# A change to a kernel

A Trainium2 kernel in raw Bass. Each change is traced through the code before it is run; then its result is given, and at the end why.

## The inputs

The reference program's inputs, by name, type and shape:

~~~text
x: float32 [8, 512, 256]
itok_B_0_8: int32 [8]
condB_tauraws: float32 [8]
cond_256: float32 [8, 64]
condB_bn2: float32 [8]
cond_1024: float32 [8, 256]
L0_cond_W1: float32 [10, 256, 64]
L0_cond_b1: float32 [10, 64]
L0_cond_W2: float32 [10, 64, 256]
L0_cond_b2: float32 [10, 256]
L0_cond_gamma: float32 [10, 256]
L0_cond_beta: float32 [10, 256]
L0_ffn_Wg: float32 [8, 256]
L0_ffn_W1: float32 [8, 256, 1024]
L0_ffn_b1: float32 [8, 1024]
L0_ffn_W2: float32 [8, 1024, 256]
L0_ffn_b2: float32 [8, 256]
L1_cond_tau_ctx: float32 []
L1_cond_Wg: float32 [256, 512]
L1_cond_bg: float32 [256]
L1_cond_Wn1: float32 [64, 256]
L1_cond_bn1: float32 [64]
L1_cond_Wsoma: float32 [256, 256]
L1_cond_bsoma: float32 [256]
L1_cond_Wtemp: float32 [256, 256]
L1_cond_btemp: float32 [256]
L1_cond_Wout: float32 [256, 256]
L1_cond_gamma: float32 [256]
L1_cond_beta: float32 [256]
L1_ffn_router_w: float32 [64, 256]
L1_ffn_w_gate: float32 [64, 256, 192]
L1_ffn_w_up: float32 [64, 256, 192]
L1_ffn_w_down: float32 [64, 192, 256]
L1_ffn_ws_gate_up: float32 [256, 384]
L1_ffn_ws_down: float32 [192, 256]
~~~

## The kernel

This version passes the check below. Parts that the changes do not touch are left out, as marked.

~~~python
from contextlib import ExitStack
import concourse.bass as bass
from concourse import mybir
F32 = mybir.dt.float32
F32R = mybir.dt.float32r
BF16 = mybir.dt.bfloat16
I32 = mybir.dt.int32
U32 = mybir.dt.uint32
ALU = mybir.AluOpType
ACT = mybir.ActivationFunctionType
AX = mybir.AxisListType
P = 128
B, S, H = 8, 512, 256
TOK = B * S
CT = H // P
TT = S // P
LANGS, AD = 10, 64
E0, K0, FF0 = 8, 128, 1024
FT0 = FF0 // P
D = 8
# ... lines 21 to 23 left out
NT = TOK // P
# ... lines 25 to 27 left out
def level(m, per=1):
    return (m + 1 + CREDIT) * per
def wait_moved(eng, sem, m, per):
    if not isinstance(m, int) or m >= 0:
        eng.wait_ge(sem, (m + 1) * per)
def settle(eng, tally):
    eng.sem_inc(tally, 1)
def build(nc, t):
# ... lines 36 to 39 left out
    def sem(name, per=1):
        s = ctx.enter_context(nc.semaphore(name))
        if per:
            credited.append((s, per))
        return s
    out = t["out"]
    x_rows = t["x"].rearrange("b s h -> (b s) h")
    n0_rows = nc.dram_tensor("n0_rows", (TOK, H), F32, kind="Internal").ap()
# ... lines 48 to 50 left out
    with ctx:
        ident = sb("ident", [P, P])
# ... lines 53 to 56 left out
        before = sb("before", [NT, NT], BF16)
        mhalf = sb("mhalf", [P, TT])
        rowbase = sb("rowbase", [P, 1], I32)
        rowbase_f = sb("rowbase_f", [P, 1])
        zeros = sb("zeros", [P, TOK // 4 * H // P])
        wg0 = sb("wg0", [P, CT, E0])
        gam0 = sb("gam0", [P, B, CT])
        bet0 = sb("bet0", [P, B, CT])
# ... lines 65 to 95 left out
        w1s = sb("w1s", [P, CT * FF0])
        w2s = sb("w2s", [P, FT0 * H])
        w1_hi, w1_lo, w2_hi, w2_lo = zip(*(
            [sb(f"{n}{p}", [P, CT * FF0], F32R) for n in ("w1_hi", "w1_lo", "w2_hi", "w2_lo")] for p in range(2)))
        b2r = [sb(f"b2r{p}", [P, H]) for p in range(2)]
        idxT = sb("idxT", [P, B, E0], I32)
        gateT = sb("gateT", [P, B, E0])
# ... lines 103 to 105 left out
        w1c = [sb(f"w1c{p}", [P, CT, AD]) for p in range(2)]
        w2c = [sb(f"w2c{p}", [AD + 1, H]) for p in range(2)]
        b1c = [sb(f"b1c{p}", [AD, 1]) for p in range(2)]
        xT = sb("xT", [P, CT, S])
        hT = sb("hT", [AD + 1, S])
# ... lines 111 to 115 left out
        nrm = [sb(f"nrm{p}", [P, TT, H]) for p in range(2)]
        yT = sb("yT", [P, CT, S])
        lg0 = sb("lg0", [P, B, TT, E0])
        red0 = sb("red0", [P, B * TT])
        prob = sb("prob", [P, TT, B * E0])
        ranks = sb("ranks", [B * E0, S])
        gval = sb("gval", [B * E0, K0])
        gidx = sb("gidx", [B * E0, K0], U32)
        gidx_f = sb("gidx_f", [B * E0, K0])
# ... lines 125 to 200 left out
            return bank[:, n:n + 2, :].rearrange("p k (j c) -> p (k j) c", c=H)
        FR = FF1 - P
        LAST = slice(P - FR, P)
        assert FR == P - FR
        loaded0 = sem("loaded0", 0)
        loaded1 = sem("loaded1", 0)
# ... lines 207 to 212 stand in the diff
        prep1a = sem("prep1a", 0)
        N_CONST0 = 2
        a_in = [sem(f"a_in{p}", 16 * 7) for p in range(2)]
        a_stored = [sem(f"a_stored{p}", 16) for p in range(2)]
        a_xTm, a_xT, a_hm, a_h, a_ad, a_y, a_mv, a_rstd, a_nrm, a_nT, a_yT, a_lgm, a_lg = (
            sem("a_" + n) for n in ("xTm", "xT", "hm", "h", "ad", "y", "mv", "rstd", "nrm", "nT", "yT", "lgm", "lg"))
        k_sub, k_exp, k_prob, k_pT, k_sel, k_idx, k_tab = (
            sem("k_" + n, 0) for n in ("sub", "exp", "prob", "pT", "sel", "idx", "tab"))
        b_w1, b_w2 = sem("b_w1", 16), sem("b_w2", 32)
        b_w1h, b_w1l, b_w2h, b_w2l = sem("b_w1h"), sem("b_w1l"), sem("b_w2h"), sem("b_w2l")
        b_hi, b_lo, b_xraw = sem("b_hi"), sem("b_lo"), sem("b_xraw")
        b_got = [sem(f"b_got{p}", 0) for p in range(2)]
        b_put = [sem(f"b_put{p}", 0) for p in range(2)]
        b_take, b_place, e_gi, e_pi = sem("b_take"), sem("b_place"), sem("e_gi"), sem("e_pi")
        b_T, b_exT, b_hm, b_h, b_o, b_oa, b_out = (
            sem("b_" + n) for n in ("T", "exT", "hm", "h", "o", "oa", "out"))
        c_r1, c_r2, c_sp2 = sem("c_r1"), sem("c_r2"), sem("c_sp2")
        c_m8, c_t8, c_sp, c_cut, c_scan = (sem("c_" + n) for n in ("m8", "t8", "sp", "cut", "scan"))
        c_in = [sem(f"c_in{p}", 16) for p in range(2)]
        c_xr, c_zst, c_ost = sem("c_xr", 16), sem("c_zst", 16), sem("c_ost", 16)
        (c_Tm, c_x1T, c_ctx, c_wgm, c_wgt, c_gat, c_h1m, c_h1, c_som, c_so, c_mm, c_md, c_u, c_acc,
         c_tem, c_gt, c_pr, c_om, c_mv, c_rs, c_no, c_zm, c_zT, c_lgm, c_neg, c_ex, c_top, c_zr,
         c_bm, c_bt, c_hsB, c_am, c_at, c_hsA, c_dm, c_fin) = (
            sem("c_" + n) for n in (
# ... lines 237 to 239 left out
        e_w = [sem(f"e_w{i}", 32) for i in range(4)]
        e_got = [sem(f"e_got{i}", 0) for i in range(4)]
        e_put = [sem(f"e_put{p}", 0) for p in range(2)]
        e_sum = sem("e_sum", 0)
        (e_ms, e_R, e_Rc, e_B, e_S, e_G, e_slot, e_T, e_xT, e_gu, e_sg, e_h, e_d, e_ys) = (
            sem("e_" + n) for n in ("ms", "R", "Rc", "B", "S", "G", "slot", "T", "xT", "gu", "sg", "h", "d", "ys"))
        block = ctx.enter_context(nc.Block())
        def prev(h, p):
# ... lines 248 to 260 stand in the diff
            with eng.Fori(1, n - 2) as k:
                group(k, True, False, False)
            group(n - 2, False, False, False)
            group(n - 1, False, False, True)
        def ffn(eng, group):
            group(0, False)
            with eng.Fori(1, E0 // 2 - 1) as g:
                group(g, False)
            group(E0 // 2 - 1, True)
        def ahead(work, b, p, d, front, middle):
# ... lines 271 to 273 left out
            elif front:
                work(b + 1, 1 - p, d + 2 - D)
        def conditioning(eng, first, step):
            first()
            step(0, 0, True, True, True, False, False)
            step(0, 1, True, True, True, True, False)
            with eng.Fori(1, B // 2 - 1) as i:
                step(i, 0, True, True, True, True, True)
                step(i, 1, True, True, True, True, True)
            step(B // 2 - 1, 0, False, True, True, True, True)
            step(B // 2 - 1, 1, False, False, True, True, True)
            step(B // 2, 0, False, False, False, True, True)
            step(B // 2, 1, False, False, False, False, True)
        @block.sync
        def _(sp):
            def a_load(h, p):
                b = 2 * h + p
                sp.wait_ge(a_y, level(b - 2))
                settle(sp, tally)
                lang = sp.value_load(t["ids"][0:1, bass.ds(b, 1)], min_val=0, max_val=LANGS - 1)
                sp.dma_start(xt[p][:, :, :], x_rows[bass.ds(b * S, S), :].rearrange("(t p) c -> p t c", p=P)).then_inc(a_in[p], 16)
                sp.dma_start(w1c[p][:, :, :], t["aW1"].rearrange("l (c p) a -> l p c a", p=P)[bass.ds(lang, 1), :, :, :].rearrange("l p c a -> (l p) c a")).then_inc(a_in[p], 16)
                sp.dma_start(w2c[p][0:AD, :], t["aW2"][bass.ds(lang, 1), :, :].rearrange("l a c -> (l a) c")).then_inc(a_in[p], 16)
                sp.dma_start(w2c[p][AD:AD + 1, :], t["ab2"][bass.ds(lang, 1), :]).then_inc(a_in[p], 16)
# ... lines 298 to 311 stand in the diff
                    sp.wait_ge(b_w1l, level(e - 1))
                    sp.dma_start(w1s[:, :].rearrange("p (c f) -> p c f", c=CT), t["fW1"].rearrange("e (c p) f -> e p c f", p=P)[bass.ds(e, 1), :, :, :].rearrange("e p c f -> (e p) c f")).then_inc(b_w1, 16)
                    sp.wait_ge(b_w2l, level(e - 1))
                    sp.wait_ge(b_oa, level(2 * (e - 2) + 1))
                    sp.dma_start(w2s[:, :].rearrange("p (f c) -> p f c", c=H), t["fW2"].rearrange("e (f p) c -> e p f c", p=P)[bass.ds(e, 1), :, :, :].rearrange("e p f c -> (e p) f c")).then_inc(b_w2, 16)
                    sp.dma_start(b2r[q][:, :], t["fb2"][bass.ds(e, 1), :].to_broadcast([P, H])).then_inc(b_w2, 16)
            ffn(sp, b_load)
            wait_moved(sp, b_put[0], E0 - 1, 64)
            def c_load(h, p):
                b = 2 * h + p
                sp.wait_ge(c_Tm, level(b - 2))
                sp.dma_start(x1t[p][:, :, :], x1_rows[bass.ds(b * S, S), :].rearrange("(t p) c -> p t c", p=P)).then_inc(c_in[p], 16)
# ... lines 324 to 326 left out
            def c_step(h, p, load, front, middle, gate, share):
# ... lines 328 to 330 left out
                if isinstance(b, int) and b == 1:
                    wait_moved(sp, b_put[1], E0 - 1, 64)
                if share:
                    q = b - 2
                    sp.wait_ge(c_fin, level(q - 1))
                    sp.dma_start(xr[:, :, :], x1_rows[bass.ds(q * S, S), :].rearrange("(t p) c -> p t c", p=P)).then_inc(c_xr, 16)
                    sp.wait_ge(c_zr, level(q))
                    sp.dma_start(z_rows[bass.ds(q * S, S), :].rearrange("(t p) c -> p t c", p=P), zrow[:, :, :]).then_inc(c_zst, 16)
                    sp.wait_ge(c_fin, level(q))
                    sp.dma_start(out[bass.ds(q * S, S), :].rearrange("(t p) c -> p t c", p=P), ost[:, :, :]).then_inc(c_ost, 16)
            conditioning(sp, c_first, c_step)
            def e_load(k):
                for i in range(4):
                    e = 4 * k + i
                    sp.wait_ge(e_d, level(e - 4))
                    sp.dma_start(wex[i][:, :], t["mwp"][bass.ds(e, 1), :, :].rearrange("e p w -> (e p) w")).then_inc(e_w[i], 16)
                    sp.dma_start(wdb[i][LAST, :], t["mwd"][bass.ds(e, 1), :, :].rearrange("e f c -> (e f) c")).then_inc(e_w[i], 16)
            with sp.Fori(0, E1 // 4) as k:
                e_load(k)
            sp.wait_ge(e_sum, 16)
        @block.gpsimd
        def _(pool):
# ... lines 353 to 362 stand in the diff
            G.memset(before[:, :], 1.0)
            pool.drain()
# ... lines 365 to 372 stand in the diff
            G.iota(iota_p[:, :], [[0, 1]], base=0, channel_multiplier=1, allow_small_or_imprecise_dtypes=True)
            pool.drain()
            G.iota(dummy_row[:, :], [[0, 1]], base=TOK, channel_multiplier=1, allow_small_or_imprecise_dtypes=True)
            pool.drain()
            G.iota(rowbase[:, :], [[0, 1]], base=0, channel_multiplier=S // E0)
            pool.drain()
# ... lines 379 to 387 stand in the diff
            pool.drain()
            G.affine_select(out=before[:, :], in_=before[:, :], compare_op=ALU.is_ge, fill=0.0, base=-1,
                            pattern=[[1, NT]], channel_multiplier=-1)
            for part in range(3):
                pool.drain()
                G.affine_select(out=spread[:, :, :], in_=spread[:, :, :], compare_op=ALU.not_equal, fill=1.0,
                                base=-32 * part, pattern=[[-1, D], [0, P]], channel_multiplier=1)
            pool.drain().then_inc(consts, 1)
            def a_pow(h, p):
                b = 2 * h + p
                pool.wait_ge(a_mv, level(b))
                pool.wait_ge(a_nrm, level(b - 2))
                settle(pool, tally)
                G.tensor_scalar(veps[:, :], mv[p][:, :, 1], EPS, None, ALU.add)
                pool.drain()
                G.tensor_tensor(rstd[p][:, :], veps[:, :], mhalf[:, :], ALU.pow).then_inc(a_rstd, 1)
                pool.drain()
            with pool.Fori(0, B // 2) as i:
# ... lines 406 to 409 left out
            for p in range(2):
                pool.wait_ge(a_stored[p], level(B // 2 - 1, 16))
            def b_gather(g, r):
# ... lines 413 to 415 left out
                G.tensor_copy(take[p][:, :], idxT[:, 4 * p:4 * p + 4, bass.ds(e, 1)].rearrange("p b e -> p (b e)")).then_inc(b_take, 1)
                pool.wait_ge(b_take, level(s))
                settle(pool, tally)
                for j in range(4):
                    G.indirect_dma_start(xg0[p][:, j, :], None, n0_rows[:, :],
                                         bass.IndirectOffsetOnAxis(ap=take[p][:, j:j + 1], axis=0)).then_inc(b_got[p], 16)
            def b_scatter(g, r):
# ... lines 423 to 426 left out
                G.tensor_copy(put[p][:, :], idxT[:, 4 * p:4 * p + 4, bass.ds(e, 1)].rearrange("p b e -> p (b e)")).then_inc(b_place, 1)
                pool.wait_ge(b_place, level(s))
                settle(pool, tally)
                for j in range(4):
                    G.indirect_dma_start(x1_rows[:, :], bass.IndirectOffsetOnAxis(ap=put[p][:, j:j + 1], axis=0),
                                         ob[p][:, j, :], None, compute_op=ALU.add).then_inc(b_put[p], 16)
            def rstd_of(q):
# ... lines 434 to 436 left out
                G.tensor_scalar(veps1[:, :], mv1[:, :, 1], 4 * EPS, None, ALU.add)
                pool.drain()
                G.tensor_tensor(rstd1[:, :], veps1[:, :], mhalf[:, :], ALU.pow).then_inc(c_rs, 1)
            def first_rest(n, pn):
                pool.wait_ge(c_sp, level(n))
                G.tensor_tensor(rest[:, :], m8[:, :], parts[pn][:, :], ALU.subtract).then_inc(c_r1, 1)
            def second_rest(n, pn):
# ... lines 444 to 446 left out
                G.tensor_tensor(rest[64:MR, :], rest[64:MR, :], parts[pn][64:MR, :], ALU.subtract).then_inc(c_r2, 1)
                pool.drain()
            def drive_of(b, p, d):
# ... lines 450 to 452 left out
                G.tensor_tensor(drive[d % 4][:, :, :], gated2[p][:, :, :],
                                md[d % 2][:, :].unsqueeze(1).to_broadcast([P, CT, S]), ALU.mult).then_inc(c_u, 1)
            def b_group(g, last):
                for r in range(4):
                    if r < 2:
                        b_gather(g, r + 2)
                    elif not last:
                        b_gather(g + 1, r - 2)
                    if last and r == 3:
# ... lines 462 to 467 left out
            def step(h, p, load, front, middle, gate, share):
                b = 2 * h + p
                for d in range(D):
                    ahead(drive_of, b, p, d, front, middle)
                    if d == 2 and front:
                        first_rest(b + 1, 1 - p)
                    if d == 3 and front:
# ... lines 475 to 482 left out
            pool.wait_ge(c_zst, level(B - 1, 16))
            pool.wait_ge(c_ost, level(B - 1, 16))
            def e_gather(k, i):
# ... lines 486 to 489 left out
                G.tensor_copy(gi[i][:, :], slots[:, bass.ds(e, 1)]).then_inc(e_gi, 1)
                pool.wait_ge(e_gi, level(e))
                settle(pool, tally)
                G.indirect_dma_start(xg1[i][:, :], None, z_rows[:, :],
                                     bass.IndirectOffsetOnAxis(ap=gi[i][:, :], axis=0)).then_inc(e_got[i], 16)
            def e_scatter(k, i):
# ... lines 496 to 498 left out
                G.tensor_copy(pi[i][:, :], slots[:, bass.ds(e, 1)]).then_inc(e_pi, 1)
                pool.wait_ge(e_pi, level(e))
                settle(pool, tally)
                G.indirect_dma_start((out, odd_rows)[i % 2][:, :], bass.IndirectOffsetOnAxis(ap=pi[i][:, :], axis=0),
                                     ys[i][:, :], None, compute_op=ALU.add).then_inc(e_put[i % 2], 16)
            def e_group(k, prepare, first, last):
                for i in range(4):
                    if i < 1:
                        e_gather(k, i + 3)
                    elif not last:
# ... lines 509 to 511 left out
                    elif not first:
# ... lines 513 to 519 left out
                wait_moved(pool, e_put[p], E1 // 2 - 1, 16)
            pool.dma_start(out[0:TOK, :].rearrange("(a r) c -> a (r c)", a=P),
                           odd_rows[0:TOK, :].rearrange("(a r) c -> a (r c)", a=P),
                           accum_op=ALU.add, max_dma_last_dim=8192).then_inc(e_sum, 16)
        @block.scalar
        def _(act):
# ... lines 526 to 536 stand in the diff
            def a_back(h, p):
                b = 2 * h + p
                act.wait_ge(a_nT, level(b))
                act.wait_ge(a_lgm, level(b - 1))
                settle(act, tally)
                for c in range(CT):
# ... lines 543 to 552 stand in the diff
            for n in range(4):
# ... lines 554 to 559 stand in the diff
                    (wsoma[:, :, :], t["cWsomaT"].rearrange("(c p) e -> p c e", p=P)),
                    (wtemp[:, :, :], t["cWtempT"].rearrange("(c p) e -> p c e", p=P)),
                    (wout[:, :, :], t["cWoutT"].rearrange("(c p) e -> p c e", p=P)),
                    (wn1[:, :, :], t["cWn1T"].rearrange("(c p) e -> p c e", p=P)),
                    (wn2[:, :], t["cWn2T"]),
                    (router[:, :, :], t["routerT"].rearrange("(c p) e -> p c e", p=P)),
# ... lines 566 to 581 left out
                    (blend[:, :, :], t["blendT"].rearrange("(c p) d -> p c d", p=P))):
                act.dma_start(dst, src).then_inc(loaded1, 16)
                n += 1
            assert n == N_LOADED1
            for first in (True, False):
                src, dst, came, split = ((w1s, w1_hi, b_w1, b_w1h) if first else (w2s, w2_hi, b_w2, b_w2h))
# ... lines 588 to 595 stand in the diff
                                               (w2s, w2_hi, b_w2, b_w2h, b_o))
                if n == 0:
                    act.wait_ge(came, level(e, 16 if first else 32))
                    act.wait_ge(used, level(8 * (2 * (e - 2) + 1) + 7) if first else level(2 * (e - 2) + 1))
                o = A.activation(dst[q][:, n * WC:(n + 1) * WC], src[:, n * WC:(n + 1) * WC], ACT.Copy)
                o.then_inc(split, 1)
            def b_group(g, last):
                for r in range(4):
                    s, e, p, q = 4 * g + r, 2 * g + (r >> 1), r & 1, r >> 1
                    act.wait_ge(b_o, level(s - 1))
                    for f in range(FT0 + 1):
                        if f < FT0:
# ... lines 608 to 610 left out
                            A.activation(h1_raw[f % 4][:, :], bank[:, 2 + f % 4, :], ACT.Gelu_apprx_tanh,
                                         bias=b1_0[:, bass.ds(e, 1), f]).then_inc(b_h, 1)
                        if f:
                            act.wait_ge(b_h, level(8 * s + f - 1))
                            A.activation(h1_hi[:, f - 1, :], h1_raw[(f - 1) % 4][:, :], ACT.Copy).then_inc(b_hi, 1)
                    if not (last and q == 1):
# ... lines 617 to 620 left out
            A.activation(alpha[:, :], tau[:, :], ACT.Exp)
            A.activation(blend[:, :, :], blend[:, :, :], ACT.Exp)
            act.drain().then_inc(prep1, 1)
            def mod(b, p, d):
                act.wait_ge(c_mm, level(D * b + d))
                act.wait_ge(c_u, level(D * b + d - 2))
                A.activation(md[d % 2][:, :], bank[:, 6 + d % 2, :], ACT.Copy).then_inc(c_md, 1)
            def x1T_out(n):
# ... lines 629 to 631 left out
                A.activation(x1T[:, :, :], two(4), ACT.Copy).then_inc(c_x1T, 1)
            def wg_out(n):
                act.wait_ge(c_wgm, level(n))
                act.wait_ge(c_gat, level(n - 1))
                for c in range(CT):
                    o = A.activation(wgt[:, c, :], bank[:, 2 + c, :], ACT.Tanh, bias=bg_h[:, c:c + 1], scale=0.5)
                o.then_inc(c_wgt, 1)
            def h1_out(n):
                act.wait_ge(c_h1m, level(n))
                act.wait_ge(c_m8, level(n - 1))
                A.activation(h1T[:, :], bank[0:HN, 4, :], ACT.Gelu, bias=bn1[:, :]).then_inc(c_h1, 1)
            def t8_out(n, pn):
                act.wait_ge(c_m8, level(n))
                act.wait_ge(c_cut, level(n - 1))
                A.activation(t8[:, :], bank[0:MR, 4, :], ACT.Tanh, bias=bn2_h[:, :], scale=0.5).then_inc(c_t8, 1)
                act.drain()
                A.activation(m8[:, :], t8[:, :], ACT.Copy, bias=2.0)
                act.drain()
                act.wait_ge(c_mm, level(D * (n - 2) + D - 1))
                A.activation(parts[pn][:, :], m8[:, :], ACT.Copy).then_inc(c_sp, 1)
            def second_part(n, pn):
                act.wait_ge(c_r1, level(n))
                A.activation(parts[pn][32:64, :], rest[32:64, :], ACT.Copy)
                A.activation(parts[pn][64:MR, :], rest[64:MR, :], ACT.Copy).then_inc(c_sp2, 1)
            def third_part(n, pn):
                act.wait_ge(c_r2, level(n))
                A.activation(parts[pn][64:MR, :], rest[64:MR, :], ACT.Copy).then_inc(c_cut, 1)
            def soma_out(n, pn):
                act.wait_ge(c_som, level(n))
                act.wait_ge(c_pr, level(n - 2))
                for c in range(CT):
                    o = A.activation(soma[pn][:, c, :], bank[:, 2 + c, :], ACT.Gelu, bias=bsoma[:, c:c + 1])
                o.then_inc(c_so, 1)
            def gate_out(q):
                act.wait_ge(c_tem, level(q))
                act.wait_ge(c_pr, level(q - 1))
                for c in range(CT):
                    o = A.activation(gt[:, c, :], bank[:, 4 + c, :], ACT.Tanh, bias=btemp_h[:, c:c + 1], scale=0.5)
                o.then_inc(c_gt, 1)
            def z_out(q):
                act.wait_ge(c_zm, level(q))
                act.wait_ge(c_am, level(q - 1))
                for c in range(CT):
                    o = A.activation(zT[:, c, :], bank[:, c, :], ACT.Identity, bias=bet1[:, c:c + 1],
                                     scale=gam1[:, c:c + 1])
                o.then_inc(c_zT, 1)
            def shared_b_out(q):
                act.wait_ge(c_bm, level(q))
                act.wait_ge(c_hsB, level(q - 1))
                A.activation(sgB[:, :], bank[0:FR, 2, :], ACT.Tanh, scale=0.5).then_inc(c_bt, 1)
            def exponentials(q):
                act.wait_ge(c_neg, level(q))
                act.wait_ge(c_zr, level(q - 1))
                A.activation(ex[:, :, :], neg[:, :, :], ACT.Exp).then_inc(c_ex, 1)
            def shared_out(q):
                act.wait_ge(c_am, level(q))
                A.activation(sgA[:, :], bank[:, 2, :], ACT.Tanh, scale=0.5).then_inc(c_at, 1)
            def step(h, p, load, front, middle, gate, share):
                b = 2 * h + p
                for d in range(D):
                    ahead(mod, b, p, d, front, middle)
                    if d == 0 and front:
# ... lines 694 to 699 left out
                    if d == 2 and front:
                        t8_out(b + 1, 1 - p)
                    if d == 3 and front:
                        second_part(b + 1, 1 - p)
                    if d == 4 and front:
                        wg_out(b + 1)
                        third_part(b + 1, 1 - p)
                    if d == 6 and front:
# ... lines 708 to 726 left out
            def silu(k, i):
# ... lines 728 to 730 left out
                A.activation(sg1[i % 2][:, 0, :], bank[:, 4 + i % 2, 0:P], ACT.Silu)
                A.activation(sg1[i % 2][LAST, 1, :], bank[0:FR, 4 + i % 2, P:2 * P], ACT.Silu).then_inc(e_sg, 1)
            def weigh(k, i):
# ... lines 734 to 736 left out
                A.activation(ys[i][:, :], bank[:, 6 + i % 2, 0:H], ACT.Copy, scale=share[i][:, :]).then_inc(e_ys, 1)
            def e_group(k, prepare, first, last):
                for i in range(4):
                    silu(k, i)
                    if i:
                        weigh(k, i - 1)
                    elif not first:
                        weigh(k - 1, 3)
            experts(act, e_group)
            weigh(E1 // 4 - 1, 3)
# ... lines 747 to 756 stand in the diff
                V.tensor_tensor(y[p][:, :, :], rows4(3), xt[p][:, :, :], ALU.add).then_inc(a_y, 1)
                dve.drain()
                for j in range(TT):
                    V.bn_stats(stat[:, j, :], y[p][:, j, :])
                dve.drain()
                for j in range(TT):
                    o = V.bn_aggr(mv[p][:, j, :], stat[:, j, :])
                dve.drain().then_inc(a_mv, 1)
            def a_norm(h, p):
                b = 2 * h + p
                dve.wait_ge(a_rstd, level(b))
                dve.wait_ge(a_stored[p], level(h - 1, 16))
                dve.wait_ge(a_nT, level(b - 2))
                for j in range(TT):
                    o = V.tensor_scalar(nrm[p][:, j, :], y[p][:, j, :], mv[p][:, j, 0:1], rstd[p][:, j:j + 1],
                                        ALU.subtract, ALU.mult)
                o.then_inc(a_nrm, 1)
            def a_logits(h, p):
# ... lines 775 to 793 stand in the diff
            V.tensor_reduce(red0[:, :], lgf, AX.X, ALU.max)
            dve.drain()
            V.tensor_tensor(lgf, lgf, rd, ALU.subtract)
            dve.drain().then_inc(k_sub, 1)
            dve.wait_ge(k_exp, 1)
            V.tensor_reduce(red0[:, :], lgf, AX.X, ALU.add)
            dve.drain()
            V.reciprocal(red0[:, :], red0[:, :])
            dve.drain()
            for j in range(TT):
                V.tensor_tensor(prob[:, j, :].rearrange("p (b e) -> p b e", e=E0), lg0[:, :, j, :],
                                red0[:, :].rearrange("p (b t) -> p b t", t=TT)[:, :, j].unsqueeze(2).to_broadcast([P, B, E0]),
                                ALU.mult)
            dve.drain().then_inc(k_prob, 1)
# ... lines 808 to 820 stand in the diff
            dve.drain()
            V.tensor_scalar(gidx_f[:, :], gidx_f[:, :], rowbase_f[0:B * E0, :], None, ALU.add)
            dve.drain().then_inc(k_sel, 1)
            dve.wait_ge(k_idx, 1)
# ... lines 825 to 830 stand in the diff
                                          (w2s, w2_hi, w2_lo, b_w2h, b_w2l))
                dve.wait_ge(up, level(4 * e + n))
                at = slice(n * WC, (n + 1) * WC)
                o = V.tensor_tensor(lo[q][:, at], src[:, at], hi[q][:, at].bitcast(F32), ALU.subtract)
                if n == 3:
                    o.then_inc(split, 1)
            def b_exT_out(s, p):
# ... lines 838 to 848 left out
                V.tensor_tensor(ex_lo[p][:, :, :], ex_raw[:, :, :], ex_hi[p][:, :, :].bitcast(F32),
                                ALU.subtract).then_inc(b_exT, 1)
            def b_o_out(g, r):
# ... lines 852 to 857 left out
                V.tensor_tensor(ob[p][:, :, :], ob[p][:, :, :],
                                gateT[:, 4 * p:4 * p + 4, bass.ds(e, 1)].to_broadcast([P, 4, H]),
                                ALU.mult).then_inc(b_out, 1)
            def b_group(g, last):
                for r in range(4):
# ... lines 863 to 865 left out
                    for f in range(FT0):
                        dve.wait_ge(b_hi, level(8 * s + f))
                        V.tensor_tensor(h1_lo[:, f, :], h1_raw[f % 4][:, :], h1_hi[:, f, :].bitcast(F32),
                                        ALU.subtract).then_inc(b_lo, 1)
                    if not (last and r == 3):
                        b_exT_out(4 * g + r + 1, (r + 1) & 1)
                    if not (last and q == 1):
# ... lines 873 to 885 left out
            V.tensor_tensor(blend[:, :, :], blend[:, :, :], blend_m[:, :].unsqueeze(2).to_broadcast([P, CT, D]), ALU.subtract)
# ... lines 887 to 941 left out
            def normalise(q):
# ... lines 943 to 945 left out
                for j in range(TT):
                    o = V.tensor_scalar(zrow[:, j, 0:H], rows4(0)[:, j, :], mv1[:, j, 0:1], rstd1[:, j:j + 1],
                                        ALU.subtract, ALU.mult)
                o.then_inc(c_no, 1)
            lgp = bank[:, 0, 0:TT * E1].rearrange("p (t e) -> p t e", e=E1)
            def pick(q):
# ... lines 952 to 957 left out
                V.tensor_tensor(neg[:, :, :], lgp, top8[:, :, 0:1].to_broadcast([P, TT, E1]), ALU.subtract).then_inc(c_neg, 1)
# ... lines 959 to 961 left out
                V.tensor_tensor(mask[:, :, :], rep[:, :, :], lgp, ALU.not_equal).then_inc(c_top, 1)
                dve.drain()
                V.tensor_copy(mask_all[:, :, bass.ds(q * TT, TT)].rearrange("p e t -> p t e"), mask[:, :, :])
# ... lines 965 to 985 left out
            def finish(q):
                dve.wait_ge(c_dm, level(q))
                dve.wait_ge(c_xr, level(q, 16))
                dve.wait_ge(c_ost, level(q - 1, 16))
                V.scalar_tensor_tensor(ost[:, :, :], rows4(4), 0.5, xr[:, :, :], ALU.mult, ALU.add).then_inc(c_fin, 1)
            def step(h, p, load, front, middle, gate, share):
                b = 2 * h + p
                for d in range(D):
# ... lines 994 to 1000 left out
                    if d == 0 and front:
# ... lines 1002 to 1015 left out
                    if d == 5 and front:
                        gate_in(b + 1, 1 - p)
                    if d == 5 and share:
                        finish(b - 2)
# ... lines 1020 to 1026 left out
            def prep(k, part):
                if part == 0:
                    dve.wait_ge(e_R, level(k - 1))
                    V.tensor_copy(mstat[:, :, :], mask_all[:, bass.ds(4 * k, 4), :]).then_inc(e_ms, 1)
# ... lines 1031 to 1046 left out
                else:
# ... lines 1048 to 1057 left out
                    V.scalar_tensor_tensor(slot_f[:, :], pos[:, :], dummy_row[:, :], meta[:, :, 1], ALU.subtract, ALU.add)
# ... lines 1059 to 1061 left out
                    V.tensor_scalar(slots[:, bass.ds(4 * k, 4)], slot_g[:, :], dummy_row[:, :], None, ALU.add).then_inc(e_slot, 1)
            def xgT_out(k, i):
# ... lines 1064 to 1067 left out
                V.tensor_copy(share[i][:, :], xg1[i][:, bass.ds(H + e, 1)])
# ... lines 1069 to 1079 left out
            def e_group(k, prepare, first, last):
                for i in range(4):
# ... lines 1082 to 1085 left out
                    elif not last:
# ... lines 1087 to 1089 left out
                        prep(k + 2, i + 1)
            for k in range(2):
                for part in range(4):
                    prep(k, part)
            xgT_out(0, 0)
            experts(dve, e_group)
# ... lines 1096 to 1104 stand in the diff
                for c in range(CT):
# ... lines 1106 to 1118 stand in the diff
                    o = T.matmul(rows4(3)[:, j, :], hT[:, j * P:(j + 1) * P], w2c[p][:, :], start=True, stop=True)
                o.then_inc(a_ad, 1)
            def a_backT(h, p):
                b = 2 * h + p
                pe.wait_ge(a_nrm, level(b))
                pe.wait_ge(a_yT, level(b - 1))
                for c in range(CT):
                    for j in range(TT):
                        o = T.transpose(bank[:, 5 + c, j * P:(j + 1) * P], nrm[p][:, j, c * P:(c + 1) * P], ident[:, :])
                o.then_inc(a_nT, 1)
            def a_logits(h, p):
                b = 2 * h + p
                pe.wait_ge(a_yT, level(b))
                pe.wait_ge(a_lg, level(b - 1))
                for j in range(TT):
                    for c in range(CT):
# ... lines 1135 to 1147 stand in the diff
            o.then_inc(k_pT, 1)
            pe.wait_ge(k_sel, 1)
            T.transpose(bank[:, 1, 0:B * E0], gidx_f[:, :], ident[0:B * E0, 0:B * E0])
            T.transpose(bank[:, 1, B * E0:2 * B * E0], gval[:, :], ident[0:B * E0, 0:B * E0]).then_inc(k_idx, 1)
            pe.wait_ge(k_tab, 1)
            def b_T_in(s, p, m):
                wait_moved(pe, b_got[p], m, 64)
                pe.wait_ge(b_xraw, level(s - 1))
                for j in range(4):
                    for c in range(CT):
                        o = T.transpose(bank[:, c, j * P:(j + 1) * P], xg0[p][:, j, c * P:(c + 1) * P], ident[:, :])
                o.then_inc(b_T, 1)
            def b_group(g, last):
                for r in range(4):
                    p, q, s, e = r & 1, r >> 1, 4 * g + r, 2 * g + (r >> 1)
                    if p == 0:
                        pe.wait_ge(b_w1l, level(e))
                    pe.wait_ge(b_exT, level(s))
                    for f in range(FT0):
                        pe.wait_ge(b_h, level(8 * s + f - 4))
                        for c in range(CT):
                            at = slice(c * FF0 + f * P, c * FF0 + (f + 1) * P)
                            for n, (w, x) in enumerate(((w1_hi, ex_hi), (w1_hi, ex_lo), (w1_lo, ex_hi))):
# ... lines 1171 to 1173 left out
                    if not (last and r == 3):
                        b_T_in(s + 1, 1 - p, 2 * g + (r + 1) // 2)
                    pe.wait_ge(b_lo, level(8 * s + 7))
                    if p == 0:
                        pe.wait_ge(b_w2l, level(e))
                    pe.wait_ge(b_oa, level(s - 1))
                    for j in range(4):
                        rows = slice(j * P, (j + 1) * P)
                        for f in range(FT0):
                            for n, (x, w) in enumerate(((h1_hi, w2_hi), (h1_hi, w2_lo), (h1_lo, w2_hi))):
# ... lines 1184 to 1187 left out
                        if last and r == 3:
# ... lines 1189 to 1194 left out
            def project(o_banks, w, src):
                for n in range(CT):
                    k = len(src)
                    for c in range(k):
                        o = T.matmul(bank[:, o_banks + n, :], w[:, c, n * P:(n + 1) * P], src[c], start=(c == 0),
                                     stop=(c == k - 1))
                return o
            def x1T_in(n, hn, pn):
# ... lines 1203 to 1206 left out
                for c in range(CT):
                    for j in range(TT):
                        o = T.transpose(bank[:, 4 + c, j * P:(j + 1) * P], x1t[pn][:, j, c * P:(c + 1) * P], ident[:, :])
# ... lines 1210 to 1215 left out
            def temp_in(q, pq, front):
                pe.wait_ge(c_acc, level(q))
                if front:
# ... lines 1219 to 1225 left out
            def wg_in(n, half):
# ... lines 1227 to 1229 left out
                for c, src in enumerate((x1T[:, 0, :], x1T[:, 1, :], ctxT[:, 0, :], ctxT[:, 1, :])):
                    o = T.matmul(bank[:, 2 + half, :], wg1[:, c, half * P:(half + 1) * P], src, start=(c == 0),
# ... lines 1232 to 1245 left out
            def z_in(q):
                pe.wait_ge(c_no, level(q))
                for c in range(CT):
                    for j in range(TT):
                        o = T.transpose(bank[:, c, j * P:(j + 1) * P], zrow[:, j, c * P:(c + 1) * P], ident[:, :])
# ... lines 1251 to 1258 left out
            def shared_b_in(q, front):
                if front:
# ... lines 1261 to 1266 left out
            def shared_a_in(q):
                pe.wait_ge(c_hsB, level(q))
                for n, lo in ((0, 0), (1, 2 * P)):
                    for c in range(CT):
                        o = T.matmul(bank[:, 2 + n, :], ws_gu[:, c, lo:lo + P], zT[:, c, :], start=(c == 0),
                                     stop=(c == CT - 1))
                o.then_inc(c_am, 1)
            def down_in(q, gate, front):
# ... lines 1275 to 1277 left out
                if front:
# ... lines 1279 to 1284 left out
            def step(h, p, load, front, middle, gate, share):
                b = 2 * h + p
                for d in range(D):
                    ahead(mod, b, p, d, front, middle)
                    if d == 0 and front:
# ... lines 1290 to 1292 left out
                    if d == 1 and gate:
                        temp_in(b - 1, 1 - p, front)
                    if d == 2 and front:
# ... lines 1296 to 1298 left out
                    if d == 3 and front:
                        wg_in(b + 1, 0)
                    if d == 4 and front:
                        wg_in(b + 1, 1)
                    if d == 4 and share:
                        down_in(b - 2, gate, front)
                    if d == 6 and front:
# ... lines 1306 to 1312 left out
                    if d == 7 and gate:
                        shared_b_in(b - 1, front)
# ... lines 1315 to 1334 left out
            pe.wait_ge(c_fin, level(B - 1))
# ... lines 1336 to 1351 left out
            def rows_in(k, i):
# ... lines 1353 to 1355 left out
                for c in range(CT):
                    o = T.transpose(bank[:, 3 * (i % 2), c * P:(c + 1) * P], xg1[i][:, c * P:(c + 1) * P], ident[:, :])
# ... lines 1358 to 1377 left out
            def e_group(k, prepare, first, last):
                for i in range(4):
# ... lines 1380 to 1382 left out
                    elif not last:
# ... lines 1384 to 1388 left out
                    elif not first:
# ... lines 1390 to 1397 left out
LAYOUT = [
# ... lines 1399 to 1402 left out
    ("fWgT", "L0_ffn_Wg", "transposed"), ("fW1", "L0_ffn_W1", ""), ("fb1", "L0_ffn_b1", "partition first"),
# ... lines 1404 to 1411 left out
def kernel(**inputs):
# ... lines 1413 to 1417 left out
    gate, up = (np.asarray(inputs[name]).reshape(E1, CT, P, FF1).swapaxes(1, 2) for name in ("L1_ffn_w_gate", "L1_ffn_w_up"))
    wdown = np.asarray(inputs["L1_ffn_w_down"])
    up = np.concatenate([up[..., P:], up[..., :P]], axis=-1)
    both = np.concatenate([gate, up], axis=-1).reshape(E1, P, CT * 2 * FF1)
    packed = {"mwp": np.concatenate([both, wdown[:, :P]], axis=-1), "mwd": wdown[:, P:]}
# ... lines 1423 to 1439 left out
~~~

## The check

Each version is built for the chip and then run in the instruction-level simulator with its race detector on. The run must end, and the outputs must be finite and agree with the reference within bounds. A version can fail by a data race, a semaphore race, a deadlock, NaN or inf, wrong values, a read of memory that it has not written, or a refusal by the build. The simulator fills memory that was never written with NaN and refuses most reads of bytes that still belong to an earlier tile. The race detector takes semaphore waits and drains, with what follows from them, as order. Queue order serves between TensorE's matmuls and transposes, except in the row-tile case below; on another engine it does not order a compute instruction's write after an earlier compute instruction's read, whatever the distance. It also counts as data races, when nothing orders them, two engines on one PSUM bank and 32-partition quadrant, reads included; two matmuls from different row tiles of one tiling mode into one bank and quadrant; and two Pool instructions in which different Q7 cores both read or both write the same 16 partitions, the cores being counted from each operand's start partition. A wait on an engine's compute instruction covers its earlier compute instructions. Most reads of SBUF or PSUM bytes last written under another tensor's name are refused, padding included.

## Change 1, to the kernel above

~~~diff
--- before.py
+++ after.py
@@ -207,6 +207,7 @@
         x1_set = sem("x1_set", 0)
         z_dummy = sem("z_dummy", 0)
         zeros_set = sem("zeros_set", 0)
+        ident_set = sem("ident_set", 0)
         consts = sem("consts", 0)
         tally = sem("tally", 0)
         prep1 = sem("prep1", 0)
@@ -248,13 +249,13 @@
             return (h, 0) if p else (h - 1, 1)
         def nxt(h, p):
             return (h + 1, 0) if p else (h, 1)
-        def staggered(eng, front, both, back):
-            front(0, 0)
+        def adapters(eng, first, both, finish):
+            first()
             with eng.Fori(0, B // 2 - 1) as i:
                 both(i, 1)
                 both(i + 1, 0)
-            both(B // 2 - 1, 1)
-            back(B // 2 - 1, 1)
+            both(B // 2 - 1, 1, True)
+            finish()
         def experts(eng, group):
             n = E1 // 4
             group(0, True, True, False)
@@ -298,14 +299,9 @@
                 sp.dma_start(b1c[p][:, :], t["ab1"][bass.ds(lang, 1), :].rearrange("l a -> a l")).then_inc(a_in[p], 16)
                 sp.dma_start(gam0[:, bass.ds(b, 1), :].rearrange("p b c -> p (b c)"), t["agam"][bass.ds(lang, 1), :, :].rearrange("l p c -> (l p) c")).then_inc(a_in[p], 16)
                 sp.dma_start(bet0[:, bass.ds(b, 1), :].rearrange("p b c -> p (b c)"), t["abet"][bass.ds(lang, 1), :, :].rearrange("l p c -> (l p) c")).then_inc(a_in[p], 16)
-            def a_store(h, p):
-                b = 2 * h + p
-                sp.wait_ge(a_nrm, level(b))
-                sp.dma_start(n0_rows[bass.ds(b * S, S), :].rearrange("(t p) c -> p t c", p=P), nrm[p][:, :, :]).then_inc(a_stored[p], 16)
-            def a_both(h, p):
-                a_load(h, p)
-                a_store(*prev(h, p))
-            staggered(sp, a_load, a_both, a_store)
+            with sp.Fori(0, B // 2) as i:
+                a_load(i, 0)
+                a_load(i, 1)
             def b_load(g, last):
                 for q in range(2):
                     e = 2 * g + q
@@ -353,10 +349,14 @@
             G = nc.gpsimd
             for s, per in credited:
                 pool.sem_inc(s, CREDIT * per)
+            G.memset(ident[:, :], 0.0)
+            pool.drain()
+            G.memset(hT[AD:AD + 1, :], 1.0)
+            pool.drain()
+            G.affine_select(out=ident[:, :], in_=ident[:, :], compare_op=ALU.not_equal, fill=1.0, base=0,
+                            pattern=[[-1, P]], channel_multiplier=1)
+            pool.drain().then_inc(ident_set, 1)
             G.memset(bn2_h[:, :], 0.0)
-            G.memset(zeros[:, :], 0.0).then_inc(zeros_set, 1)
-            pool.drain()
-            G.memset(ident[:, :], 0.0)
             pool.drain()
             G.memset(tri[:, :], 1.0)
             pool.drain()
@@ -365,8 +365,6 @@
             G.memset(spread[:, :, :], 0.0)
             pool.drain()
             G.memset(mhalf[:, :], -0.5)
-            pool.drain()
-            G.memset(hT[AD:AD + 1, :], 1.0)
             pool.drain()
             G.iota(iota_f[:, :], [[1, P]], base=0, channel_multiplier=0, allow_small_or_imprecise_dtypes=True)
             pool.drain()
@@ -379,9 +377,6 @@
             G.memset(Rx[:, :, P + 2], 1.0)
             pool.drain()
             G.iota(Rx[:, :, P + 1], [[0, 4]], base=0, channel_multiplier=P, allow_small_or_imprecise_dtypes=True)
-            pool.drain()
-            G.affine_select(out=ident[:, :], in_=ident[:, :], compare_op=ALU.not_equal, fill=1.0, base=0,
-                            pattern=[[-1, P]], channel_multiplier=1)
             pool.drain()
             G.affine_select(out=tri[:, :], in_=tri[:, :], compare_op=ALU.is_ge, fill=0.0, base=0,
                             pattern=[[1, P]], channel_multiplier=-1)
@@ -526,11 +521,13 @@
             A = nc.scalar
             act.dma_start(wg0[:, :, :], t["fWgT"].rearrange("(c p) e -> p c e", p=P)).then_inc(loaded0, 16)
             act.dma_start(b1_0[:, :, :], t["fb1"]).then_inc(loaded0, 16)
-            def a_front(h, p):
+            def a_xT_out(h, p):
                 b = 2 * h + p
                 act.wait_ge(a_xTm, level(b))
                 act.wait_ge(a_hm, level(b - 1))
                 A.activation(xT[:, :, :], two(0), ACT.Copy).then_inc(a_xT, 1)
+            def a_front(h, p):
+                b = 2 * h + p
                 act.wait_ge(a_hm, level(b))
                 act.wait_ge(a_ad, level(b - 1))
                 A.activation(hT[0:AD, :], bank[0:AD, 2, :], ACT.Relu, bias=b1c[p][:, :]).then_inc(a_h, 1)
@@ -543,10 +540,24 @@
                     o = A.activation(yT[:, c, :], bank[:, 5 + c, :], ACT.Identity,
                                      bias=bet0[:, bass.ds(b, 1), c], scale=gam0[:, bass.ds(b, 1), c])
                 o.then_inc(a_yT, 1)
-            def a_both(h, p):
+            def a_store(h, p):
+                b = 2 * h + p
+                act.wait_ge(a_nrm, level(b))
+                act.dma_start(n0_rows[bass.ds(b * S, S), :].rearrange("(t p) c -> p t c", p=P), nrm[p][:, :, :]).then_inc(a_stored[p], 16)
+            def a_both(h, p, last=False):
                 a_front(h, p)
                 a_back(*prev(h, p))
-            staggered(act, a_front, a_both, a_back)
+                if not last:
+                    a_xT_out(*nxt(h, p))
+                a_store(*prev(h, p))
+            def a_first():
+                a_xT_out(0, 0)
+                a_front(0, 0)
+                a_xT_out(0, 1)
+            def a_last():
+                a_back(B // 2 - 1, 1)
+                a_store(B // 2 - 1, 1)
+            adapters(act, a_first, a_both, a_last)
             act.dma_start(x1_rows.rearrange("(a r) c -> a (r c)", a=P), x_rows.rearrange("(a r) c -> a (r c)", a=P)).then_inc(x1_set, 16)
             act.wait_ge(zeros_set, 1)
             act.dma_start(z_rows[TOK:TOK + P, :], zeros[:, 0:ZW]).then_inc(z_dummy, 16)
@@ -554,6 +565,8 @@
                 rows = odd_rows[n * TOK // 4:(n + 1) * TOK // 4, :]
                 act.dma_start(rows.rearrange("(a r) c -> a (r c)", a=P), zeros[:, :]).then_inc(z_dummy, 16)
             act.dma_start(odd_rows[TOK:TOK + P, :], zeros[:, 0:H]).then_inc(z_dummy, 16)
+            act.wait_ge(k_sub, 1)
+            A.activation(lg0[:, :, :, :], lg0[:, :, :, :], ACT.Exp).then_inc(k_exp, 1)
             n = 0
             for dst, src in (
                     (wg1[:, :, :], t["cWgT"].rearrange("(c p) e -> p c e", p=P)),
@@ -588,8 +601,6 @@
                 act.wait_ge(came, level(0, 16 if first else 32))
                 for n in range(4):
                     A.activation(dst[0][:, n * 512:(n + 1) * 512], src[:, n * 512:(n + 1) * 512], ACT.Copy).then_inc(split, 1)
-            act.wait_ge(k_sub, 1)
-            A.activation(lg0[:, :, :, :], lg0[:, :, :, :], ACT.Exp).then_inc(k_exp, 1)
             WC = CT * FF0 // 4
             def w_hi(e, q, first, n):
                 src, dst, came, split, used = ((w1s, w1_hi, b_w1, b_w1h, b_hm) if first else
@@ -747,10 +758,7 @@
         @block.vector
         def _(dve):
             V = nc.vector
-            dve.wait_ge(consts, 1)
-            V.tensor_scalar(rowbase[:, :], rowbase[:, :], -S, None, ALU.bitwise_and)
-            dve.drain()
-            V.tensor_copy(rowbase_f[:, :], rowbase[:, :])
+            V.memset(zeros[:, :], 0.0).then_inc(zeros_set, 1)
             def a_front(h, p):
                 b = 2 * h + p
                 dve.wait_ge(a_ad, level(b))
@@ -775,19 +783,18 @@
                 b = 2 * h + p
                 dve.wait_ge(a_lgm, level(b))
                 V.tensor_copy(lg0[:, bass.ds(b, 1), :, :].rearrange("p b t e -> p (b t e)"), bank[:, 7, 0:TT * E0]).then_inc(a_lg, 1)
-            def a_both(h, p):
+            def a_both(h, p, last=False):
                 a_norm(*prev(h, p))
                 a_front(h, p)
                 a_logits(*prev(h, p))
-            def a_back(h, p):
-                a_norm(h, p)
-                a_logits(h, p)
-            staggered(dve, a_front, a_both, a_back)
-            for first in (True, False):
-                src, hi, lo, up, split = ((w1s, w1_hi, w1_lo, b_w1h, b_w1l) if first else
-                                          (w2s, w2_hi, w2_lo, b_w2h, b_w2l))
-                dve.wait_ge(up, level(3))
-                V.tensor_tensor(lo[0][:, :], src[:, :], hi[0][:, :].bitcast(F32), ALU.subtract).then_inc(split, 1)
+            def a_last():
+                a_norm(B // 2 - 1, 1)
+                a_logits(B // 2 - 1, 1)
+            adapters(dve, lambda: a_front(0, 0), a_both, a_last)
+            dve.wait_ge(consts, 1)
+            V.tensor_scalar(rowbase[:, :], rowbase[:, :], -S, None, ALU.bitwise_and)
+            dve.drain()
+            V.tensor_copy(rowbase_f[:, :], rowbase[:, :])
             lgf = lg0[:, :, :, :].rearrange("p b t e -> p (b t) e")
             rd = red0[:, :].unsqueeze(2).to_broadcast([P, B * TT, E0])
             dve.drain()
@@ -808,13 +815,10 @@
             dve.wait_ge(k_pT, 1)
             V.tensor_copy(ranks[:, :], bank[0:B * E0, 0, :])
             dve.drain()
-            with dve.Fori(0, 1) as _one:
-                pass
             for r in range(K0 // 8):
                 V.max(gval[:, 8 * r:8 * r + 8], ranks[:, :])
                 dve.drain()
                 V.max_index(gidx[:, 8 * r:8 * r + 8], gval[:, 8 * r:8 * r + 8], ranks[:, :])
-                dve.drain()
                 V.match_replace(ranks[:, :], gval[:, 8 * r:8 * r + 8], ranks[:, :], -1.0)
                 dve.drain()
             V.tensor_copy(gidx_f[:, :], gidx[:, :])
@@ -825,6 +829,11 @@
             V.tensor_copy(idxT[:, :, :].rearrange("p b e -> p (b e)"), bank[:, 1, 0:B * E0])
             V.tensor_copy(gateT[:, :, :].rearrange("p b e -> p (b e)"), bank[:, 1, B * E0:2 * B * E0])
             dve.drain().then_inc(k_tab, 1)
+            for first in (True, False):
+                src, hi, lo, up, split = ((w1s, w1_hi, w1_lo, b_w1h, b_w1l) if first else
+                                          (w2s, w2_hi, w2_lo, b_w2h, b_w2l))
+                dve.wait_ge(up, level(3))
+                V.tensor_tensor(lo[0][:, :], src[:, :], hi[0][:, :].bitcast(F32), ALU.subtract).then_inc(split, 1)
             WC = CT * FF0 // 4
             def w_lo(e, q, first, n):
                 src, hi, lo, up, split = ((w1s, w1_hi, w1_lo, b_w1h, b_w1l) if first else
@@ -1096,9 +1105,9 @@
         @block.tensor
         def _(pe):
             T = nc.tensor
-            pe.wait_ge(consts, 1)
+            pe.wait_ge(ident_set, 1)
             pe.wait_ge(loaded0, 16 * N_CONST0)
-            def a_front(h, p, mid=None):
+            def a_xT_in(h, p):
                 b = 2 * h + p
                 pe.wait_ge(a_in[p], level(h, 16 * 7))
                 pe.wait_ge(a_xT, level(b - 1))
@@ -1106,13 +1115,15 @@
                     for j in range(TT):
                         o = T.transpose(bank[:, c, j * P:(j + 1) * P], xt[p][:, j, c * P:(c + 1) * P], ident[:, :])
                 o.then_inc(a_xTm, 1)
+            def a_hidden(h, p):
+                b = 2 * h + p
                 pe.wait_ge(a_xT, level(b))
                 pe.wait_ge(a_h, level(b - 1))
                 for c in range(CT):
                     o = T.matmul(bank[0:AD, 2, :], w1c[p][:, c, :], xT[:, c, :], start=(c == 0), stop=(c == CT - 1))
                 o.then_inc(a_hm, 1)
-                if mid:
-                    mid()
+            def a_adapted(h, p):
+                b = 2 * h + p
                 pe.wait_ge(a_h, level(b))
                 pe.wait_ge(a_y, level(b - 1))
                 for j in range(TT):
@@ -1135,13 +1146,23 @@
                         o = T.matmul(bank[:, 7, j * E0:(j + 1) * E0], yT[:, c, j * P:(j + 1) * P], wg0[:, c, :],
                                      start=(c == 0), stop=(c == CT - 1))
                 o.then_inc(a_lgm, 1)
-            def a_both(h, p):
-                a_front(h, p, lambda: a_backT(*prev(h, p)))
+            def a_both(h, p, last=False):
+                a_hidden(h, p)
+                a_backT(*prev(h, p))
+                a_adapted(h, p)
+                if not last:
+                    a_xT_in(*nxt(h, p))
                 a_logits(*prev(h, p))
-            def a_back(h, p):
-                a_backT(h, p)
-                a_logits(h, p)
-            staggered(pe, a_front, a_both, a_back)
+            def a_first():
+                a_xT_in(0, 0)
+                a_hidden(0, 0)
+                a_adapted(0, 0)
+                a_xT_in(0, 1)
+            def a_last():
+                a_backT(B // 2 - 1, 1)
+                a_logits(B // 2 - 1, 1)
+            adapters(pe, a_first, a_both, a_last)
+            pe.wait_ge(consts, 1)
             pe.wait_ge(k_prob, 1)
             for j in range(TT):
                 o = T.transpose(bank[0:B * E0, 0, j * P:(j + 1) * P], prob[:, j, :], ident[:, :])
~~~

### Trace

1. Hunks in order.
   - `ident_set` semaphore added, uncredited.
   - `staggered` becomes `adapters` (first, both, finish).
   - SP: `a_store` leaves; a plain loop of `a_load` remains.
   - Pool: `ident` and `hT[AD:AD + 1, :]` are set first, then `ident_set`. The `zeros` memset leaves and `bn2_h` comes later.
   - ACT: `a_front` is split into `a_xT_out` and `a_front`. `a_store` arrives (`nrm`, `n0_rows`, `a_stored`).
   - ACT: the `k_sub` wait and Exp move ahead of the `loaded1` DMAs.
   - DVE: `zeros` memset first, and the `rowbase` work moves after the adapters.
   - DVE: `w1_lo`/`w2_lo` of expert 0 move after `k_tab`.
   - DVE top-k: the empty Fori leaves, and one drain between `V.max_index` and `V.match_replace` leaves.
   - PE: waits `ident_set`, with `consts` awaited after the adapters. `a_front` is split into `a_xT_in`, `a_hidden` and `a_adapted` (banks 0, 1, 2, 3, 4).

2. `ident_set`: is every early PE operand covered? Pool runs memset `ident`, drain, memset `hT[64:65]`, drain, affine_select `ident`, then `pool.drain().then_inc(ident_set, 1)`. PE waits `pe.wait_ge(ident_set, 1)` before any transpose. `a_adapted` reads `hT` row 64 later in the same queue. Both writes are complete by then. One incrementer and the value 1 leave no semaphore ambiguity.

3. Adapter schedule, B = 8. `first` handles batch 0 and also `a_xT_in(0, 1)`.
   - Fori i = 0: `both(0,1)` is b=1 and `both(1,0)` is b=2.
   - i = 1: b=3, 4. i = 2: b=5, 6.
   - Then `both(3, 1, True)` is b=7.
   - `nxt(0,1)` = (1,0) and `nxt(1,0)` = (1,1), so transposes for b=2 to 7 each occur once. The one for 7 comes from `both(3,0)`, and the last trip adds none.

4. Deadlock between PE and ACT at b=3?
   - PE: hidden(3) needs `a_xT` of 3, issued by ACT at the end of trip 2. backT(2) needs `a_nrm` of 2 and `a_yT` of 1. adapted(3) needs `a_h` of 3 and `a_y` of 2. xT_in(4) needs `a_in` and `a_xT` of 3. logits(2) needs `a_yT` of 2.
   - ACT: front(3) needs hm(3) and ad(2). back(2) needs nT(2) and lgm(1). xT_out(4) needs xTm(4) and hm(3). store(2) needs nrm(2).
   - DVE: norm(2), front(3), logits(2). norm(2) needs rstd(2), nT(0) and the store of batch 0, which ACT issued in trip 1.
   - SP's load(4) waits `a_y` of 2, made in DVE's trip 2.
   
   Every requirement is produced earlier, so no cycle appears.

5. Buffer reuse in that schedule.
   - Banks 0 and 1: xT_in(4) waits `a_xT` of 3, so ACT's read is over.
   - `xT`: xT_out(4) waits `a_hm` of 3, so the matmuls are over.
   - `xt[p]` and `w1c[p]`: load(b) waits `a_y` of b-2. DVE's add comes after `a_ad`, which follows the matmuls.
   - `b1c[p]`: read before `a_h`, which precedes `a_ad` and `a_y`.
   - `nrm[p]`: norm(b) waits `level(h - 1, 16)` on `a_stored[p]`. For b=7, h=3, the level covers stores 1, 3 and 5.
   
   A DMA issued from ACT reads `nrm` only after `act.wait_ge(a_nrm, level(b))`. Pool still waits both `a_stored` before gathering `n0_rows`.

6. `zeros`: written by DVE as `V.memset(zeros[:, :], 0.0).then_inc(zeros_set, 1)`. ACT waits `zeros_set` 1 before the `z_rows` and `odd_rows` DMAs. The semaphore has one printed incrementer left, so the printed readers are ordered.

7. Were ACT's writes into Pool-initialised buffers ordered by the old `consts` wait on PE? ACT once inherited it through `a_xTm`, and PE no longer waits there. The `loaded1` DMAs now follow `act.wait_ge(k_sub, 1)`. `k_sub` comes from a DVE drain after `dve.wait_ge(consts, 1)`, so ACT has `consts` again before those loads. The DMAs before it write `wg0`, `b1_0`, `n0_rows`, `x1_rows`, `z_rows` and `odd_rows`, none of which the printed constant setup touches.

8. Does the moved Exp close a cycle? DVE reaches `k_sub` after the adapters and `consts` only, since the `b_w1h` wait is now behind `k_tab`. ACT's `k_exp` needs `k_sub` alone. PE's `k_pT` needs `k_prob`. Later, DVE's `dve.wait_ge(up, level(3))` needs ACT's four splits, which need `b_w1`. SP issues that load freely after its a loads. No circle. `rowbase` on DVE: bitwise_and, drain, copy to `rowbase_f`, then `dve.drain()` before the reduce, and its reader comes far later.

9. Top-k loop, K0 // 8 = 16 trips. Trip r = 0:
   - `V.max(gval[:, 0:8], ranks[:, :])` reads `ranks`, then drain.
   - `V.max_index(gidx[:, 0:8], gval[:, 0:8], ranks[:, :])` reads all of `ranks`, [64, 512].
   - Immediately after it, `V.match_replace(ranks[:, :], gval[:, 0:8], ranks[:, :], -1.0)` writes `ranks`, the same 64 partitions and bytes.
   - Then drain.
   
   Is the write after max_index's read ordered by anything? The drain that stood there is deleted. max_index has no `then_inc` and no wait comes between. The drain after `V.max` precedes max_index, and the following drain comes after match_replace. Queue order on the Vector engine does not order a write after an earlier read under the check's detector. The Trainium skill's VectorE page likewise says that the automatic per-op flush is a start gap and not a visibility fence. So the two accesses to `ranks` are unordered at r = 0, and again in all 16 trips.

10. Could another order rescue step 9? match_replace's own read of `ranks` shares bytes with max_index's read, which is harmless. `gval` is read by both and was written before the drain. `gidx` is written by max_index and read only after the later drain. Only the read/write pair on `ranks` stays open, and no cross-engine wait falls between these neighbours. Values would probably still be right if the engine kept its stream order, but the check also fails on the race.

11. The remainder of DVE: `lo[0]` for expert 0 comes after `k_tab`, and PE's `b_w1l` wait still meets its increment. The removed empty Fori carried no printed wait. PE's `consts` wait before `k_prob` is satisfied by Pool independently.

12. Weighing. The adapter reshuffle, the early identity and the moved Exp all close on printed waits. The one open pair is `V.max_index` reading `ranks` against `V.match_replace` overwriting it, undrained on every schedule. No build refusal or earlier hang was found ahead of it. The forecast is a data race reported on `ranks` in the first top-k trip.

Verdict before the run: it fails with a data race (chance of passing: 5 in 100).

### Result

The version passed the check.

## Why change 1 passed

A near version failed with a data race:

~~~text
RaceCondition: Serialization hazard (Pool instruction with Q7 core 4 writing SBUF partitions 64-79 then Pool instruction with Q7 core 0 writing SBUF partitions 64-79): the earlier instruction is Pool instruction #5 and engine Pool is only synchronized with Pool instructions through #4 when the current instruction issues; two Q7 cores both reading, or both writing, the same 16 SBUF partitions at the same time can corrupt data and hang the Pool engine (seen on trn2 hardware). Make the Pool engine wait for the earlier instruction's completion before it issues the current one.
Earlier instruction:
I-531 :  PL Memset out=[dt.float32@ident_set:[[128, 128], [1, 128]]] mode=Const constant=0 
[cut]
~~~

From that version to this one:

~~~diff
--- before.py
+++ after.py
@@ -351,4 +351,5 @@
                 pool.sem_inc(s, CREDIT * per)
             G.memset(ident[:, :], 0.0)
+            pool.drain()
             G.memset(hT[AD:AD + 1, :], 1.0)
             pool.drain()
@@ -357,4 +358,5 @@
             pool.drain().then_inc(ident_set, 1)
             G.memset(bn2_h[:, :], 0.0)
+            pool.drain()
             G.memset(tri[:, :], 1.0)
             pool.drain()
~~~

The pass rests in part on the start of the Pool block. `G.memset(ident[:, :], 0.0)` starts at partition 0, so Q7 core 4 writes partitions 64-79. `G.memset(hT[AD:AD + 1, :], 1.0)` starts at partition 64 (`AD` is 64), so counting from the operand's start, core 0 handles that block. The first `pool.drain()` between them keeps the two cores apart.

The near version lacked that drain. Its message names core 4 then core 0, both writing 64-79, with the `ident` memset I-531 as the earlier instruction. The later one is cut off, and is likely the `hT` memset. The rule comes from the message. In the kernel before the change, drains and other Pool instructions stood between the two memsets, and moving them together made the drain necessary. The drain after `G.memset(bn2_h[:, :], 0.0)` is not tied to this message.

The other bold edit is the drain removed between `V.max_index` and `V.match_replace`. The run shows that the checker accepts it. Neither the printed code nor the message says by what rule. The VectorE page says that the next op does not start until the pipe empties, but adds that a next op that is not held starts earlier, so the page does not settle the order of this pair on the chip, and it was not run there.

The trace in hindsight. Step 9 went wrong. It took the deleted drain between `V.max_index(...)` and `V.match_replace(ranks[:, :], ...)` as a certain race on `ranks`, from the stated rule about a write after an earlier read, and the checker reported none. It also cited the VectorE page for support, but that page's warning and measurements concern a read after a write. Step 9 did not weigh that page's statement that `MATCH_VALUE_LOAD` with `FIND_INDEX_8`, and `MATCH_VALUE_LOAD` with `MATCH_REPLACE_8`, are two instructions each; that `V.max_index` and `V.match_replace` become these pairs is inferred from the names. Whether that pairing explains the acceptance is not shown by any run; no wait or drain stands between the two, but the certainty of step 10 that the check fails on this pair was unearned, and the data race forecast in step 12 did not occur.

Step 2 passed over the place that mattered. It listed memset `ident`, drain, memset `hT[64:65]`, but asked only whether PE saw finished data. Comparing start partitions 0 and 64 against the check's Q7 rule would have shown that the drain between them is essential.

To carry over. When Pool initialisers are moved next to each other, count the Q7 cores from each operand's start partition and look for a wait or an explicit drain wherever different cores both read or both write the same 16 partitions. A read-after-write warning for VectorE does not by itself prove that an undrained write after a read races.
